# A change to a kernel

A Trainium2 kernel in raw Bass. Each change is traced through the code before it is run; then its result is given, and at the end why.

## The inputs

The reference program's inputs, by name, type and shape:

~~~text
x: float32 [12500, 16]
src: int32 [412500]
dst: int32 [412500]
edge_attr_8: float32 [412500, 8]
edge_weight1: float32 [412500, 1]
L0_gnn_edge_w: float32 [3, 8, 256]
L0_gnn_edge_b: float32 [3, 256]
L0_gnn_root_w: float32 [3, 16, 16]
L0_gnn_root_b: float32 [3, 16]
L0_gnn_bn_gamma: float32 [2, 16]
L0_gnn_bn_beta: float32 [2, 16]
L0_gnn_pred_w: float32 [16, 16]
L0_gnn_pred_b: float32 [16]
L1_gnn_W: float32 [16, 16]
L1_gnn_b: float32 [16]
~~~

## The kernel

This version passes the check below. Parts that the changes do not touch are left out, as marked.

~~~python
# ... lines 1 to 3 stand in the diff
from contextlib import ExitStack
F32, BF16, F16, I32 = mybir.dt.float32, mybir.dt.bfloat16, mybir.dt.float16, mybir.dt.int32
F32R = mybir.dt.float32r
ALU = mybir.AluOpType
ACT = mybir.ActivationFunctionType
AX = mybir.AxisListType
P = 128
N, D, EF, E, LAYERS = 12500, 16, 8, 412500, 3
FB = EF + 1
ROW = FB * D
ZONES = 4
NEAR = 25
NB = ZONES * NEAR
LANES = N // NB
DIGITS = P - LANES
NPAD = NB * P
T = 26
CHUNKS = 124
STREAM = T * CHUNKS
EPAD = P * STREAM
SLOTS = 2
GB = 5
# ... lines 26 to 37 stand in the diff
BANKS = 4
HEAD = 4
ROW_SLOTS = 5
W0, W1, W2 = 104, 64, 62
KEY_LOADS = 3
LOOK = 2 * GB
LOOKS = NB // LOOK
FOUND = GB * W2
PE_EDGES = TP_KEYS * P
FAR = 2.0 ** 90
BIG = 1.5e38
# ... lines 49 to 56 stand in the diff
        self.sem, self.n = sem, 0
def build(nc, io):
    ctx = ExitStack()
    def sb(name, shape, dt=F32):
        return ctx.enter_context(nc.sbuf_tensor(name, shape, dt))
    def sem(name):
        return Count(ctx.enter_context(nc.semaphore(name)))
    def slots(make, name, *a):
        return [make(f"{name}{s}", *a) for s in range(SLOTS)]
    with ctx:
        conv_table = nc.dram_tensor("conv_table", (NPAD, ROW), F32, kind="Internal").ap()
        max_table = nc.dram_tensor("max_table", (NPAD, D), F32, kind="Internal").ap()
        scanned = nc.dram_tensor("scanned", (EPAD, D), F32, kind="Internal").ap()
        key_rows = nc.dram_tensor("key_rows", (1 + DIGITS, CHUNKS, PE_EDGES), F16, kind="Internal").ap()
        key_pairs = key_rows[0, :, :].rearrange("(i s) e -> i (s e)", s=SLOTS)
        digit_pairs = key_rows[1:1 + DIGITS, :, :].rearrange("k (i s) e -> k i (s e)", s=SLOTS)
        conv_rows = conv_table.rearrange("(p b) c -> p b c", p=P)
        scanned_rows = scanned.rearrange("(p t) c -> p (t c)", p=P)
        src = sb("src", [P, STREAM], I32)
        same = sb("same", [P, STREAM], BF16)
        same_first = sb("same_first", [P, CHUNKS])
        x = sb("x_res", [P, NB, D])
        h = sb("h", [P, NB, D])
        agg = sb("agg", [P, NB, D])
        root = sb("root", [P, NB, D])
        tmp = sb("tmp", [P, NB, D])
        ident = sb("ident", [P, P])
# ... lines 84 to 89 left out
        ends_i = sb("ends_i", [P, NB], I32)
        rank = sb("rank", [P, 3, NB])
        rank_i = sb("rank_i", [P, NB], I32)
        node_id = sb("node_id", [P, NB])
# ... lines 94 to 96 left out
        edge_w = sb("edge_w", [LOT, PAIR * ROW])
        stat = sb("stat", [P, NB])
        stat2 = sb("stat2", [P, NB])
# ... lines 100 to 105 left out
        head_hi = sb("head_hi", [P, NB])
        row_i = sb("row_i", [D, 3, P], I32)
        row_m = sb("row_m", [D, 6, P])
        state = sb("state", [P, D])
        state_row = sb("state_row", [D, P])
        carry_row = sb("carry_row", [D, P])
        carry = sb("carry", [P, D + 1])
        carry_hi = sb("carry_hi", [P, NB, D])
        idx = slots(sb, "idx", [P, T], I32)
        G = slots(sb, "gathered", [P, T, ROW])
# ... lines 116 to 122 stand in the diff
        run_pair = sb("run_pair", [P, SLOTS, T, D])
        run = [run_pair[:, s, :, :] for s in range(SLOTS)]
        parts = [sb(f"part{k}", [P, ZONES * NEAR, D], F32R) for k in range(2)]
        zone_lane = sb("zone_lane", [P, ZONES])
        hot_line = sb("hot_line", [P, 2])
        key_pair = sb("key_pair", [P, SLOTS, PE_EDGES], F16)
        keys = [key_pair[:, s, :] for s in range(SLOTS)]
        apart = slots(sb, "apart", [P, PE_EDGES], F16)
        hot_key = slots(sb, "hot_key", [P, ZONES, PE_EDGES], F32R)
        xe = slots(sb, "xe", [P, 2 * LOT])
        xeT = sb("xeT", [LOT, P])
        dst = G[1][:, :, :].rearrange("p t c -> p (t c)")[:, 0:STREAM].bitcast(I32)
        pe_src, pe_tmp = (t[0:CHUNKS, :, :].rearrange("p b d -> p (b d)")[:, 0:PE_EDGES].bitcast(I32)
                          for t in (agg, tmp))
        hs = slots(sb, "hs", [P, P])
        hT = slots(sb, "hT", [P, P])
        rows = slots(sb, "rows", [P, GB, ROW])
# ... lines 140 to 153 left out
        scan = [r[:, :, :].rearrange("p b c -> p (b c)")[:, 0:D * T].rearrange("p (d t) -> p d t", t=T) for r in rows]
        pT = [ctx.enter_context(nc.psum_tensor(f"pT{s}", [P, 512], F32)) for s in range(SLOTS)]
        pY = [ctx.enter_context(nc.psum_tensor(f"pY{s}", [P, 3, 512], F32)) for s in range(SLOTS)]
        pE = [pY[0][:, 0, 0:PAIR * ROW], pY[0][:, 1, 0:PAIR * ROW], pT[0][:, P:P + PAIR * ROW]]
        pA = pT[1]
        pG = [b[:, 0:NEAR * D] for b in (pY[0][:, 2, :], pY[1][:, 0, :], pY[1][:, 1, :], pY[1][:, 2, :])]
# ... lines 160 to 165 left out
        s_free = slots(sem, "s_free")
        s_idx = slots(sem, "s_idx")
        s_run = slots(sem, "s_run")
        s_scan = slots(sem, "s_scan")
        s_flags = slots(sem, "s_flags")
        s_runfree = sem("s_runfree")
        s_step = sem("s_step")
# ... lines 173 to 179 left out
        s_hs = slots(sem, "s_hs")
        s_tr = slots(sem, "s_tr")
        s_hT = slots(sem, "s_hT")
        s_mm = slots(sem, "s_mm")
        s_rows = slots(sem, "s_rows")
        s_keys = sem("s_keys")
        s_hotk = slots(sem, "s_hotk")
        s_gath = sem("s_gath")
        s_pick = sem("s_pick")
# ... lines 189 to 193 left out
        s_pe_factors = sem("s_pe_factors")
        s_multiplied = sem("s_multiplied")
# ... lines 196 to 205 left out
        def gate(eng, who, s, value):
            eng.wait_ge(s.sem, value)
            if who == "pool":
                eng.sem_inc(tick[who].sem, 1)
        def bump(s, n=1):
            s.n += n
            return s.n
        first_loads = [(row_first, io["row_first"]), (rows_two, io["pieces"]), (counting, io["counting"]),
                       (node_id, io["node_id"])]
        node_loads = [(x, io["x"]), (ident, io["ident"]), (conv_w, io["conv_w"][0]), (root, io["digit_rows"])]
        dst_loads = [(dst, io["dst"])]
        loads = [(pe_src, io["pe_src"]), (src, io["src"]), (lanes, io["lanes"]),
# ... lines 218 to 225 left out
        bump(s_in, 16 * len(loads))
        IN_ALL = s_in.n
        FIRST_ALL = bump(s_first, 16 * len(first_loads))
        NODE_ALL = bump(s_x, 16 * len(node_loads))
        DST_ALL = bump(s_dst, 16 * len(dst_loads))
        def step(e, ins):
            ins.then_inc(s_step.sem, 1)
            s_step.n += 1
            e.wait_ge(s_step.sem, s_step.n)
        def tt(e, out, a, b, op):
            return e.tensor_tensor(out, a, b, op)
        INIT_ALL = 2 + 5 * SLOTS
        def vector_start(e):
            for s in range(SLOTS):
# ... lines 240 to 242 left out
                e.memset(pe_attr[s][:, :, :], 1.0).then_inc(s_init.sem, 1)
                e.memset(xe[s][:, :], 0.0).then_inc(s_init.sem, 1)
# ... lines 245 to 252 left out
        def whole_parts(e, out, of, by, middle):
            step(e, e.tensor_scalar(out, of, by, middle, ALU.mult, ALU.add))
            step(e, e.tensor_scalar(out, out, ROUND, None, ALU.add))
            step(e, e.tensor_scalar(out, out, ROUND, None, ALU.subtract))
        def vector_same(e):
# ... lines 258 to 260 left out
            firsts = same[:, :].rearrange("p (c t) -> p c t", t=T)[:, :, 0]
            step(e, e.tensor_copy(same_first[:, :], firsts))
            e.memset(firsts, 0.0).then_inc(s_init.sem, 1)
        def vector_masks(e):
            e.wait_ge(s_in.sem, IN_ALL)
            first, last, prev_last, next_first = (edge_i[:, k:k + 1] for k in range(4))
            tt(e, edge_m[:, 0:1], first, prev_last, ALU.is_equal)
            tt(e, edge_m[:, 1:2], first, last, ALU.is_equal)
            step(e, tt(e, edge_m[:, 2:3], next_first, last, ALU.is_equal))
            step(e, tt(e, edge_m[:, 3:4], edge_m[:, 1:2], edge_m[:, 2:3], ALU.mult))
            step(e, e.tensor_scalar(edge_m[:, 4:5], edge_m[:, 3:4], -1.0, 1.0, ALU.mult, ALU.add))
            whole_parts(e, edge_m[:, 0:1], first, 1.0 / NB, 0.5 / NB - 0.5)
            step(e, e.scalar_tensor_tensor(edge_m[:, 1:2], edge_m[:, 0:1], -float(NB), first, ALU.mult, ALU.add))
            step(e, e.tensor_scalar(head_lo[:, :], lanes[:, :], edge_m[:, 0:1], edge_m[:, 4:5],
                                    ALU.is_equal, ALU.mult))
            step(e, e.tensor_scalar(head_hi[:, :], lanes[:, 0:NB], edge_m[:, 1:2], None, ALU.is_equal))
            rf, rpl, rpf = (row_i[:, k, :] for k in range(3))
            tt(e, row_m[:, 0, :], rf, rpl, ALU.is_equal)
            step(e, tt(e, row_m[:, 1, :], rpf, rpl, ALU.is_equal))
            step(e, tt(e, row_m[:, 2, :], row_m[:, 0, :], row_m[:, 1, :], ALU.mult))
            e.tensor_scalar(row_m[:, 3, :], row_m[:, 0, :], BIG, -BIG, ALU.mult, ALU.add)
            step(e, e.tensor_scalar(row_m[:, 4, :], row_m[:, 2, :], BIG, -BIG, ALU.mult, ALU.add))
            whole = pe_tmp.bitcast(F32)
            whole_parts(e, whole, pe_src, 1.0 / NEAR, 0.5 / NEAR - 0.5)
            e.tensor_copy(apart[0][0:CHUNKS, :], whole).then_inc(s_v.sem, 1)
            step(e, e.scalar_tensor_tensor(pe_src, whole, -float(NEAR), pe_src, ALU.mult, ALU.add))
            e.tensor_scalar(keys[1][0:CHUNKS, :], pe_src, float(ZONES * ZONES), None, ALU.is_ge).then_inc(s_v.sem, 1)
            step(e, e.tensor_scalar(pe_tmp, pe_src, ZONES - 1, None, ALU.bitwise_and))
            e.tensor_copy(apart[1][0:CHUNKS, :], pe_tmp).then_inc(s_v.sem, 1)
            step(e, e.tensor_scalar(pe_src, pe_src, 2, ZONES - 1, ALU.logical_shift_right, ALU.bitwise_and))
            e.tensor_copy(keys[0][0:CHUNKS, :], pe_src).then_inc(s_v.sem, 1)
        on("vector")(vector_start)
        def masks_and_keys():
            on("vector")(vector_masks)
            v = s_v.n
            bump(s_v, 1 + DIGITS)
            def sync_keys(e):
                for k, (n, half) in enumerate(((0, apart[0]), (3, keys[1]), (1, apart[1]), (2, keys[0]))):
                    e.wait_ge(s_v.sem, v + k + 1)
                    e.dma_start(key_rows[n, :, :], half[0:CHUNKS, :]).then_inc(s_keys.sem, 16)
                e.wait_ge(s_keys.sem, 16 * (1 + DIGITS))
# ... lines 302 to 313 left out
        credits("dve", "vector", [s_pick] * BANKS)
        s_pick.n = BANKS
        credits("dve", "vector", [s_multiplied] * 2)
        s_multiplied.n = 2
# ... lines 318 to 324 left out
        def spread(t):
            return t.unsqueeze(2).to_broadcast([P, NB, D])
        def norm_relu():
            a0 = s_a.n
            bump(s_a)
            bump(s_v)
            v0 = s_v.n
            def vec(e):
                step(e, e.tensor_reduce(stat[:, :], x[:, :, :], AX.X, ALU.add))
                step(e, e.tensor_scalar(stat[:, :], stat[:, :], 1.0 / D, None, ALU.mult))
                step(e, tt(e, h[:, :, :], x[:, :, :], spread(stat[:, :]), ALU.subtract))
                step(e, tt(e, tmp[:, :, :], h[:, :, :], h[:, :, :], ALU.mult))
                step(e, e.tensor_reduce(stat2[:, :], tmp[:, :, :], AX.X, ALU.add))
                e.tensor_scalar(stat2[:, :], stat2[:, :], 1.0 / D, LN_EPS, ALU.mult,
# ... lines 339 to 341 left out
                step(e, tt(e, tmp[:, :, :], h[:, :, :], spread(stat2[:, :]), ALU.mult))
# ... lines 343 to 349 left out
        def publish_h():
            bump(s_v)
            on("vector")(lambda e: e.memset(sink[:, :], 0.0).then_inc(s_v.sem, 1))
        def node_product(weights, width, evacuate, wait_weights=None, h_ready=None):
            v_ready = s_v.n if h_ready is None else h_ready
            b = {k: [c.n for c in cs] for k, cs in
                 dict(hs=s_hs, tr=s_tr, hT=s_hT, mm=s_mm, rows=s_rows).items()}
            per_bank = 512 // width if width * GB > 512 else GB
            pieces = [(k, min(per_bank, GB - k)) for k in range(0, GB, per_bank)]
            it = GROUPS // SLOTS
            def act_stage(e, i, s):
                hf = h[:, :, :].rearrange("p b d -> p (b d)")
                e.copy(hs[s][:, 0:GB * D], hf[:, bass.ds((i * SLOTS + s) * GB * D, GB * D)]
                       ).then_inc(s_hs[s].sem, 1)
            def act_pair(e, i, more):
                for s in range(SLOTS):
# ... lines 366 to 369 left out
                    e.copy(hT[s][:, :], pT[s][:, 0:P]).then_inc(s_hT[s].sem, 1)
            def act(e):
# ... lines 372 to 375 left out
                with e.Fori(0, it - 1) as i:
# ... lines 377 to 379 left out
            def pe_turn(e, i, s):
                gate(e, "pe", s_hs[s], i + (b["hs"][s] + 1))
                e.transpose(pT[s][:, 0:P], hs[s][:, :], ident[:, :]).then_inc(s_tr[s].sem, 1)
            def pe_pair(e, i, more):
                for s in range(SLOTS):
# ... lines 385 to 388 left out
                    for n, (k, m) in enumerate(pieces):
                        ins = e.matmul(pY[s][:, n, 0:m * width], hT[s][:, :],
                                       weights[:, k * width:(k + m) * width], start=True, stop=True)
                    ins.then_inc(s_mm[s].sem, 1)
            def pe(e):
                if wait_weights is not None:
# ... lines 395 to 397 left out
                with e.Fori(0, it - 1) as i:
# ... lines 399 to 402 left out
            for cs in (s_hs, s_tr, s_hT, s_mm, s_rows):
                for c in cs:
                    bump(c, it)
        def table_product(wait_weights, h_ready):
            def evacuate(pieces, it, b):
                stored = [sem(f"s_store{len(programs['sync'])}_{r}") for r in range(ROW_SLOTS)]
                flat = root[:, :, :].rearrange("p b d -> p (b d)")
                def vec(e):
                    for g in range(GROUPS):
# ... lines 412 to 415 left out
                        for n, (k, m) in enumerate(pieces):
                            ps = pY[s][:, n, 0:m * CW].rearrange("p (b c) -> p b c", c=CW)
                            e.tensor_copy(row_slots[r][:, k:k + m, :], ps[:, :, 0:ROW])
                            ins = e.tensor_copy(flat[:, g * (GB * D) + k * D:g * (GB * D) + (k + m) * D].rearrange(
                                "p (b d) -> p b d", d=D), ps[:, :, ROW:CW])
                        ins.then_inc(s_rows[s].sem, 1)
# ... lines 422 to 432 left out
                bump(s_tab)
            node_product(conv_w, CW, evacuate, wait_weights, h_ready)
        def residual_product(weights):
            def evacuate(pieces, it, b):
                (k, m), = pieces
                flat = x[:, :, :].rearrange("p b d -> p (b d)")
                def vec(e):
                    with e.Fori(0, it) as i:
                        for s in range(SLOTS):
                            gate(e, "dve", s_mm[s], i + b["mm"][s] + 1)
                            there = flat[:, bass.ds((i * SLOTS + s) * GB * D, GB * D)]
                            e.tensor_tensor(there, there, pY[s][:, 0, 0:GB * D], ALU.add).then_inc(s_rows[s].sem, 1)
                on("vector")(vec)
            node_product(weights, D, evacuate)
        def pool_gather(name, table, width, steps, iters, ready):
            got = slots(sem, f"s_got_{name}")
            b_idx = [c.n for c in s_idx]
# ... lines 450 to 459 stand in the diff
                            ).then_inc(got[s].sem, 16)
            on("gpsimd")(pool)
            for c in s_free + s_idx:
                bump(c, iters)
            return got
        def node_gather(name, indices, table, width, ready, vec_group):
            b_free = [c.n for c in s_free]
            iters = GROUPS // SLOTS
            def act(e):
                e.wait_ge(s_ends.sem, 1)
                with e.Fori(0, iters) as i:
                    for s in range(SLOTS):
                        gate(e, "act", s_free[s], i + b_free[s])
# ... lines 473 to 479 stand in the diff
                    vec_group(e, i, s, last and s == SLOTS - 1)
            def vec(e):
                with e.Fori(0, iters - 1) as i:
                    vec_pair(e, i, False)
                vec_pair(e, iters - 1, True)
            on("vector")(vec)
        def load_keys(e, keyed, n):
            flat = key_pair[:, :, :].rearrange("p s e -> p (s e)")
            wide = P - 16
            for a, b in ((0, wide), (wide, LANES)):
                e.dma_start(flat[a:b, :], key_pairs[bass.ds(n, 1), :].to_broadcast([b - a, SLOTS * PE_EDGES])
# ... lines 491 to 510 stand in the diff
            e.sem_inc(s_hotk[s].sem, 1)
        def first_keys(name):
            keyed = sem(f"s_keyed_{name}")
            b_hotk = [c.n for c in s_hotk]
            def load(n):
                def sp(e):
                    if b_hotk[0] + n:
                        for s in range(SLOTS):
                            e.wait_ge(s_hotk[s].sem, b_hotk[s] + n)
                    load_keys(e, keyed, n)
                on("sync")(sp)
            load(0)
            return keyed, lambda: load(1)
        def first_hots(keyed, tp):
            b_gath, b_abs = s_gath.n, s_abs.n
            def act(e):
# ... lines 527 to 540 stand in the diff
            b_gath, b_pick, b_xt, b_xeT, b_prod, b_abs = (
                c.n for c in (s_gath, s_pick, s_xt, s_xeT, s_prod, s_abs))
# ... lines 543 to 553 stand in the diff
            def sp_body(e, i, more_keys, more_attr):
                if more_attr:
                    gate(e, "sp", s_factors, i * SLOTS + (b_fac + SLOTS))
                    load_attr(e, i + 1)
                if more_keys:
                    for s in range(SLOTS):
                        gate(e, "sp", s_hotk[s], i + (b_hotk[s] + 2))
                    load_keys(e, keyed, i + 2)
                for s in range(SLOTS):
                    gate(e, "sp", s_run[s], i + b_run[s] + 1)
                e.dma_start(scanned_rows[:, bass.ds(i * (SLOTS * T * D), SLOTS * T * D)],
# ... lines 565 to 567 left out
            def sp(e):
                for s in range(SLOTS):
                    e.wait_ge(s_free[s].sem, b_free[s])
                load_attr(e, 0)
                with e.Fori(0, iters - 2) as i:
                    sp_body(e, i, True, True)
                sp_body(e, iters - 2, False, True)
                sp_body(e, iters - 1, False, False)
# ... lines 576 to 590 stand in the diff
                                       start=(z == 0 and k == 0), stop=(z == ZONES - 1 and k == 1))
                ins.then_inc(s_gath.sem, 1)
# ... lines 593 to 613 stand in the diff
                pe_turn(e, c1, 0)
# ... lines 615 to 621 stand in the diff
                    for j in range(2):
                        pe_step(e, c2, j)
                pe_turn(e, c1, 1)
                if c2 is not None:
                    for j in range(2, HEAD):
                        pe_step(e, c2, j)
                pe_product(e, c1, 1)
            rows_taken = [c.n for c in s_rows]
            def pe(e):
                e.wait_ge(s_v.sem, v_parts)
                for s in range(SLOTS):
                    e.wait_ge(s_rows[s].sem, rows_taken[s])
# ... lines 634 to 643 stand in the diff
                if is_max:
                    return
                gate(e, "act", s_xt, number(c) * 2 + (half + 1 + b_xt))
# ... lines 647 to 670 stand in the diff
            def act_body(e, c, c1, c3):
                act_turn(e, c1, 0)
                act_factors(e, c1)
# ... lines 674 to 721 stand in the diff
                    return marks[0]
                def need(k):
# ... lines 724 to 730 stand in the diff
                        if c2 is not None:
# ... lines 732 to 738 stand in the diff
                                                       same_first[:, bass.ds(n, 1)], msg[:, :, 0], by, join))
                def flat(t):
                    return t[:, :, :].rearrange("p d t -> p (d t)")
# ... lines 742 to 781 stand in the diff
                need(m_f)
                gate(e, "dve", s_flags[s], i + (b_flags[s] + 1))
                gate(e, "dve", s_run[s], i + b_run[s])
                e.tensor_tensor_scan(flat(scan[s]), flat(flags[s]), flat(msg), 0.0,
                                     ALU.add if is_max else ALU.mult,
                                     ALU.max if is_max else ALU.add).then_inc(s_scan[s].sem, 1)
# ... lines 788 to 818 stand in the diff
            for cc in s_run + [s_runfree] + s_hotk + s_scan + s_flags:
                bump(cc, iters)
            bump(s_abs, CHUNKS * ZONES * 2)
# ... lines 822 to 828 stand in the diff
                bump(s_prod, 2 * TILES * CHUNKS)
                bump(s_pe_factors, CHUNKS)
        def parts_of_h():
            v = bump(s_v)
            def vec(e):
                step(e, e.tensor_copy(parts[0][0:LANES, :, :], h[0:LANES, :, :]))
                step(e, tt(e, tmp[0:LANES, :, :], h[0:LANES, :, :], parts[0][0:LANES, :, :].bitcast(F32), ALU.subtract))
                e.tensor_copy(parts[1][0:LANES, :, :], tmp[0:LANES, :, :]).then_inc(s_v.sem, 1)
            on("vector")(vec)
            return v
        def hand_over_vec():
            v = bump(s_v)
            on("vector")(lambda e: e.memset(sink[:, :], 0.0).then_inc(s_v.sem, 1))
            return v
        def last_of(e, level, width, cols):
            r = rank[:, level, cols]
            step(e, e.tensor_scalar(r, r, -1.0, 0.0, ALU.add, ALU.max))
            if level:
                step(e, e.scalar_tensor_tensor(r, rank[:, level - 1, cols], float(width), r, ALU.mult, ALU.add))
        def compare(e, entries, nodes_of, out):
# ... lines 849 to 851 left out
            step(e, tt(e, hit, entries, nodes_of.unsqueeze(2).to_broadcast(shape), ALU.is_le))
# ... lines 853 to 855 left out
        def look_digits(e):
            step(e, e.tensor_scalar(rows_high, rows_two, 7, 7, ALU.logical_shift_right, ALU.logical_shift_left))
            step(e, e.tensor_scalar(rows_low, rows_two, P - 1, None, ALU.bitwise_and))
            for part, half in zip(digits, (rows_high, rows_low)):
                tt(e, part[:, 0:W1], half[:, 0:W1], half[:, W1:2 * W1], ALU.subtract)
            e.memset(digits[0][:, W1:W1 + 1], 0.0)
            step(e, e.memset(digits[1][:, W1:W1 + 1], 1.0))
            for g in range(LOOKS):
                ins = e.tensor_scalar(row_level[:, g:g + 1], row_first[:, 0:1], -float(g * LOOK), None, ALU.add)
            step(e, ins)
# ... lines 866 to 869 left out
        def look_product(e, g):
# ... lines 871 to 873 left out
            for b in range(LOOK):
                bank, at = look_banks[g % 2 * 2 + b // GB], b % GB
                for k, part in enumerate(digits):
                    ins = e.matmul(bank[:, at, :], ahead[g % 2][:, b * P:(b + 1) * P], part[:, :],
                                   start=(k == 0), stop=(k == 1))
            ins.then_inc(s_look.sem, 1)
# ... lines 880 to 902 left out
        def look_gathers():
            def pool(e):
                for b in range(NB):
# ... lines 906 to 911 left out
                    e.indirect_dma_start(
                        out=found[b // GB][:, b % GB, :], out_offset=None,
                        in_=io["dst"].rearrange("p (k w) -> (p k) w", w=W2),
                        in_offset=bass.IndirectOffsetOnAxis(ap=rank_i[:, b:b + 1], axis=0)
                    ).then_inc(s_found[b // GB].sem, 16)
            on("gpsimd")(pool)
        def look_ends(groups):
            def vec(e):
# ... lines 920 to 924 left out
                if groups[-1] == GROUPS - 1:
                    last_of(e, 2, W2, slice(0, NB))
                    e.tensor_copy(ends_i[:, :], rank[:, 2, :]).then_inc(s_ends.sem, 1)
            on("vector")(vec)
        def nodes(name, is_max, normed=False):
            run_last = run[(CHUNKS - 1) % SLOTS]
            run_v = s_run[(CHUNKS - 1) % SLOTS].n
            tab = s_tab.n
            p0, v0 = s_p.n, s_v.n
            bump(s_p, 3)
            bump(s_v, 3)
            def vec_carry(e):
                e.wait_ge(s_run[(CHUNKS - 1) % SLOTS].sem, run_v)
                e.tensor_copy(state[:, :], run_last[:, T - 1, :]).then_inc(s_v.sem, 1)
                e.wait_ge(s_p.sem, p0 + 1)
                step(e, e.memset(state_row[:, 0:1], -BIG if is_max else 0.0))
                if is_max:
                    step(e, tt(e, state_row[:, 1:P], pT[0][0:D, 0:P - 1], row_m[:, 0, 1:P], ALU.mult))
                    step(e, tt(e, state_row[:, 1:P], state_row[:, 1:P], row_m[:, 3, 1:P], ALU.add))
                    step(e, e.tensor_tensor_scan(carry_row[:, :], row_m[:, 4, :], state_row[:, :], -BIG,
                                                 ALU.add, ALU.max))
                else:
                    step(e, tt(e, state_row[:, 1:P], pT[0][0:D, 0:P - 1], row_m[:, 0, 1:P], ALU.mult))
                    step(e, e.tensor_tensor_scan(carry_row[:, :], row_m[:, 2, :], state_row[:, :], 0.0,
                                                 ALU.mult, ALU.add))
                e.memset(sink[:, :], 0.0).then_inc(s_v.sem, 1)
                e.wait_ge(s_p.sem, p0 + 2)
                step(e, e.tensor_copy(carry[:, 0:D], pT[1][:, 0:D]))
                e.tensor_tensor(carry_hi[:, :, :], head_hi[:, :].unsqueeze(2).to_broadcast([P, NB, D]),
                                carry[:, 0:D].unsqueeze(1).to_broadcast([P, NB, D]),
                                ALU.mult).then_inc(s_v.sem, 1)
            on("vector")(vec_carry)
            rows_b = [c.n for c in s_rows]
            def pe(e):
                e.wait_ge(s_v.sem, v0 + 1)
                e.transpose(pT[0][0:D, 0:P], state[:, :], ident[:, :]).then_inc(s_p.sem, 1)
                e.wait_ge(s_v.sem, v0 + 2)
                e.transpose(pT[1][:, 0:D], carry_row[:, :], ident[0:D, 0:D]).then_inc(s_p.sem, 1)
# ... lines 963 to 966 left out
                w = NB * D // 4
# ... lines 968 to 970 left out
                e.matmul(pY[0][:, 2, 0:NB], head_lo[:, :], head_hi[:, :], start=True, stop=True
                         ).then_inc(s_p.sem, 1)
            on("tensor")(pe)
            def vec_join(e):
                e.wait_ge(s_p.sem, p0 + 3)
                w = NB * D // 4
                if is_max:
                    tflat = tmp[:, :, :].rearrange("p b d -> p (b d)")
                    step(e, e.tensor_scalar(stat[:, :], pY[0][:, 2, 0:NB], BIG, -BIG, ALU.mult, ALU.add))
                    for k in range(4):
                        ins = e.tensor_copy(tflat[:, k * w:(k + 1) * w], pY[k // 2][:, k % 2, 0:w])
                    step(e, ins)
                    step(e, tt(e, tmp[:, :, :], tmp[:, :, :], spread(stat[:, :]), ALU.add))
                else:
                    flat = root[:, :, :].rearrange("p b d -> p (b d)")
                    for k in range(4):
                        ins = tt(e, flat[:, k * w:(k + 1) * w], flat[:, k * w:(k + 1) * w],
                                 pY[k // 2][:, k % 2, 0:w], ALU.add)
                    step(e, ins)
# ... lines 990 to 993 left out
            joined, by = (tmp, ALU.max) if is_max else (root, ALU.add)
            def group_of(t, i, s):
                flat = t[:, :, :].rearrange("p b d -> p (b d)")
                return flat[:, bass.ds((i * SLOTS + s) * GB * D, GB * D)].rearrange("p (b d) -> p b d", d=D)
            def chunk(e, i, s, last):
                tt(e, group_of(whole, i, s), G[s][:, 0:GB, 0:D], group_of(joined, i, s), by
# ... lines 1000 to 1058 left out
        for layer in range(LAYERS):
# ... lines 1060 to 1063 left out
            if layer == 0:
# ... lines 1065 to 1069 left out
                keyed, second_keys = first_keys("conv0")
# ... lines 1071 to 1084 left out
            keyed, second_keys = first_keys(f"after{layer}")
# ... lines 1086 to 1136 left out
def kernel(**inputs):
# ... lines 1138 to 1144 left out
    def diagonal(n, blocks, width, bias, deep=P):
# ... lines 1146 to 1152 left out
    first, last = dst[:, 0], dst[:, -1]
# ... lines 1154 to 1171 left out
    near = np.arange(NEAR)
# ... lines 1173 to 1208 left out
    got = _run(nc, [arrays], core_ids=[0]).results[0]["out"]
    return np.asarray(got).reshape(NPAD, D)[:N]
~~~

## The check

Each version is built for the chip and then run in the instruction-level simulator with its race detector on. The run must end, and the outputs must be finite and agree with the reference within bounds. A version can fail by a data race, a semaphore race, a deadlock, NaN or inf, wrong values, a read of memory that it has not written, or a refusal by the build. The simulator fills memory that was never written with NaN and refuses most reads of bytes that still belong to an earlier tile.

## Change 1, to the kernel above

~~~diff
--- before.py
+++ after.py
@@ -1,3 +1,4 @@
+import itertools
 import numpy as np
 import concourse.bass as bass
 from concourse import mybir
@@ -26,12 +27,12 @@
 GROUPS = NB // GB
 CW = ROW + D
 PER_BANK = 512 // CW
-TP_CONV, TP_MAX = 11, 12
-TP_KEYS = max(TP_CONV, TP_MAX)
-TH = -(-TP_CONV // 2)
-LOTS = ((0, TH), (TH, TP_CONV))
+TP_CONV, TP_MAX = ((11, 11), (11, 12)), ((12, 12), (12, 12))
+TP_KEYS = max(sum(TP_CONV + TP_MAX, ()))
+TH = 6
+LOTS = {tp: ((0, TH), (TH, tp)) for tp in sum(TP_CONV, ())}
 PAIR = 2
-PIECES = [[(k, min(PAIR, b - a - k)) for k in range(0, b - a, PAIR)] for a, b in LOTS]
+PIECES = {tp: [[(k, min(PAIR, b - a - k)) for k in range(0, b - a, PAIR)] for a, b in lots] for tp, lots in LOTS.items()}
 TILES = 3
 DEEP = PAIR * D
 LOT = TILES * DEEP
@@ -49,8 +50,8 @@
 ROUND = 1.5 * 2.0 ** 23
 LN_EPS = BN_EPS = 1e-5
 assert EPAD >= E and E > (P - 1) * STREAM and GROUPS * GB == NB and GROUPS % SLOTS == 0
-assert CHUNKS % SLOTS == 0 and CHUNKS <= P and LANES * NB == N and DIGITS == 3 and NEAR <= 2 * ZONES * ZONES
-assert all(len(p) == TILES for p in PIECES) and TH == PAIR * TILES and LOT + PAIR * ROW <= 512 and TP_MAX * D <= 2 * LOT and TP_CONV >= HEAD + 7 and PE_EDGES <= NB * D
+assert CHUNKS % (2 * SLOTS) == 0 and CHUNKS <= P and LANES * NB == N and DIGITS == 3 and NEAR <= 2 * ZONES * ZONES
+assert all(len(p) == TILES for lots in PIECES.values() for p in lots) and TH == PAIR * TILES and LOT + PAIR * ROW <= 512 and TP_KEYS * D <= 2 * LOT and min(sum(TP_CONV, ())) >= HEAD + 7 and PE_EDGES <= NB * D
 assert W0 * W1 * W2 == EPAD and LOOKS * LOOK == NB and W0 <= P and GB * (W1 + 1) <= 512
 class Count:
     def __init__(self, sem):
@@ -116,7 +117,7 @@
         attr_pair = sb("attr_pair", [P, SLOTS * T * EF])
         attr = [attr_pair[:, s * T * EF:(s + 1) * T * EF].rearrange("p (t f) -> p t f", f=EF) for s in range(SLOTS)]
         attr1 = [attr_pair[:, s * T:(s + 1) * T] for s in range(SLOTS)]
-        pe_attr = slots(sb, "pe_attr", [P, TP_CONV, FB])
+        pe_attr = slots(sb, "pe_attr", [P, TP_KEYS, FB])
         msg_flat = sb("msg", [P, 448])
         msg = msg_flat[:, 0:D * T].rearrange("p (d t) -> p d t", t=T)
         flags = slots(sb, "flags", [P, D, T], BF16)
@@ -450,10 +451,10 @@
             def pool(e):
                 for c, v in ready:
                     e.wait_ge(c.sem, v)
-                with e.Fori(0, iters) as i:
-                    for s in range(SLOTS):
-                        gate(e, "pool", s_idx[s], i + (b_idx[s] + 1))
-                        for t in range(steps):
+                with e.Fori(0, iters // len(steps)) as k:
+                    for q, s in itertools.product(range(len(steps)), range(SLOTS)):
+                        gate(e, "pool", s_idx[s], k * len(steps) + (q + b_idx[s] + 1))
+                        for t in range(steps[q][s]):
                             e.indirect_dma_start(
                                 out=G[s][:, t, 0:width], out_offset=None, in_=table[:, :],
                                 in_offset=bass.IndirectOffsetOnAxis(ap=idx[s][:, t:t + 1], axis=0)
@@ -473,7 +474,7 @@
                         e.copy(idx[s][:, 0:GB], indices[:, bass.ds((i * SLOTS + s) * GB, GB)]
                                ).then_inc(s_idx[s].sem, 1)
             on("scalar")(act)
-            got = pool_gather(name, table, width, GB, iters, ready)
+            got = pool_gather(name, table, width, [[GB] * SLOTS], iters, ready)
             def vec_pair(e, i, last):
                 for s in range(SLOTS):
                     gate(e, "dve", got[s], (i + 1) * (16 * GB))
@@ -491,20 +492,21 @@
                             ).then_inc(keyed.sem, 16)
             e.dma_start(flat[LANES:P, :], digit_pairs[:, bass.ds(n, 1), :].rearrange("k i c -> k (i c)")
                         ).then_inc(keyed.sem, 16)
-        def hot_zones(e, n, s, zones, b_abs, tp):
+        def hot_zones(e, n, s, zones, b_abs, tp, between=lambda: None):
             at = n * (2 * ZONES) + (b_abs + zones[0] * 2)
             cols = slice((TP_KEYS - tp) * P, PE_EDGES)
             gate(e, "act", s_abs, at)
             for k, z in enumerate(zones):
                 e.activation(apart[k][:, cols], keys[s][:, cols], ACT.Abs, bias=zone_lane[:, z:z + 1]
                              ).then_inc(s_abs.sem, 1)
+            between()
             gate(e, "act", s_abs, at + 2)
             for k, z in enumerate(zones):
                 e.activation(hot_key[s][:, z, cols], apart[k][:, cols], ACT.Relu, bias=hot_line[:, 1:2],
                              scale=hot_line[:, 0:1]).then_inc(s_abs.sem, 1)
-        def hots_begin(e, keyed, i, s, b_abs, tp):
+        def hots_begin(e, keyed, i, s, b_abs, tp, between=lambda: None):
             gate(e, "act", keyed, i * (16 * KEY_LOADS) + 16 * KEY_LOADS)
-            hot_zones(e, i * SLOTS + s, s, (0, 1), b_abs, tp)
+            hot_zones(e, i * SLOTS + s, s, (0, 1), b_abs, tp, between)
         def hots_end(e, i, s, b_abs, tp):
             hot_zones(e, i * SLOTS + s, s, (2, 3), b_abs, tp)
             gate(e, "act", s_abs, (i * SLOTS + s) * (2 * ZONES) + (b_abs + 2 * ZONES))
@@ -527,14 +529,15 @@
                 if b_gath:
                     e.wait_ge(s_gath.sem, b_gath)
                 for s in range(SLOTS):
-                    hots_begin(e, keyed, 0, s, b_abs, tp)
-                    hots_end(e, 0, s, b_abs, tp)
+                    hots_begin(e, keyed, 0, s, b_abs, tp[0][s])
+                    hots_end(e, 0, s, b_abs, tp[0][s])
             on("scalar")(act)
         def edges(name, table, width, attr_dram, attr_width, ready, is_max, v_parts, keyed):
             tp = TP_MAX if is_max else TP_CONV
-            tg = T - tp
+            tg = [[T - k for k in pair] for pair in tp]
             iters = CHUNKS // SLOTS
-            first, last = (0, 0), (iters - 1, 1)
+            rounds = iters // 2
+            first, last = (0, 0, 0), (rounds - 1, 1, 1)
             b_free, b_run, b_hotk = ([c.n for c in cs] for cs in (s_free, s_run, s_hotk))
             b_rf = s_runfree.n
             b_scan, b_flags = ([c.n for c in cs] for cs in (s_scan, s_flags))
@@ -543,11 +546,20 @@
             b_fac, b_pefac, b_mul = s_factors.n, s_pe_factors.n, s_multiplied.n
             loaded = sem(f"s_attr_{name}")
             stored = sem(f"s_stored_{name}")
-            def after(c):
-                i, s = c
-                return (i, 1) if s == 0 else (i + 1, 0)
+            def turn(c):
+                return c[0] * 2 + c[1]
+            def later(c):
+                k, q, s = c
+                return (k, 1, s) if q == 0 else (k + 1, 0, s)
             def number(c):
-                return c[0] * SLOTS + c[1]
+                return turn(c) * SLOTS + c[2]
+            def near_of(c):
+                return tg[c[1]][c[2]]
+            def far_of(c):
+                return tp[c[1]][c[2]]
+            def picked(c):
+                k, q, s = c
+                return k * sum(sum(tp, ())) + sum(sum(tp[0:q], ())) + sum(tp[q][0:s])
             pair = SLOTS * T * attr_width
             def load_attr(e, i):
                 e.dma_start(attr_pair[:, 0:pair], attr_dram[:, bass.ds(i * pair, pair)]).then_inc(loaded.sem, 16)
@@ -576,15 +588,16 @@
                 e.sem_inc(s_tab.sem, 1)
             on("sync")(sp)
             bump(s_tab)
-            def since_bank(j):
+            def since_bank(c, j):
                 if j >= BANKS:
                     return BANKS
-                return tp + j - max(k for k in range(tp) if k % BANKS == j)
+                before = tp[c[1]][0] if c[2] else tp[1 - c[1]][1]
+                return before + j - max(k for k in range(before) if k % BANKS == j)
             def pe_step(e, c, j):
-                i, s = c
+                s = c[2]
                 bank = j % BANKS
-                at = (TP_KEYS - tp + j) * P
-                gate(e, "pe", s_pick, number(c) * tp + (b_pick + j - since_bank(j) + 1))
+                at = (TP_KEYS - far_of(c) + j) * P
+                gate(e, "pe", s_pick, picked(c) + (b_pick + j - since_bank(c, j) + 1))
                 for z in range(ZONES):
                     for k, part in enumerate(parts):
                         ins = e.matmul(pG[bank], hot_key[s][:, z, at:at + P], part[:, z * NEAR:(z + 1) * NEAR, :],
@@ -593,21 +606,21 @@
             def pe_turn(e, c, half):
                 if is_max:
                     return
-                a, b = LOTS[half]
-                gate(e, "pe", s_pick, number(c) * tp + (b + b_pick))
+                a, b = LOTS[far_of(c)][half]
+                gate(e, "pe", s_pick, picked(c) + (b + b_pick))
                 gate(e, "pe", s_multiplied, number(c) * 2 + (half + b_mul))
-                e.transpose(pT[0][0:LOT, 0:P], xe[c[1]][:, half * LOT:(half + 1) * LOT], ident[:, :]
+                e.transpose(pT[0][0:LOT, 0:P], xe[c[2]][:, half * LOT:(half + 1) * LOT], ident[:, :]
                             ).then_inc(s_xt.sem, 1)
             def pe_product(e, c, half):
                 if is_max:
                     return
                 gate(e, "pe", s_xeT, number(c) * 2 + (half + 1 + b_xeT))
-                for q, (k, m) in enumerate(PIECES[half]):
+                for q, (k, m) in enumerate(PIECES[far_of(c)][half]):
                     rows_of = slice(q * DEEP, (q + 1) * DEEP)
                     e.matmul(pE[q][:, 0:m * ROW], xeT[rows_of, :], edge_w[rows_of, 0:m * ROW],
                              start=True, stop=True).then_inc(s_prod.sem, 1)
             def pe_hots(e, c):
-                gate(e, "pe", s_hotk[c[1]], c[0] + (b_hotk[c[1]] + 1))
+                gate(e, "pe", s_hotk[c[2]], turn(c) + (b_hotk[c[2]] + 1))
             def pe_body(e, c1, c2):
                 for j in range(HEAD, HEAD + 5):
                     pe_step(e, c1, j)
@@ -615,7 +628,7 @@
                 for j in range(HEAD + 5, HEAD + 7):
                     pe_step(e, c1, j)
                 pe_product(e, c1, 0)
-                for j in range(HEAD + 7, tp):
+                for j in range(HEAD + 7, far_of(c1)):
                     pe_step(e, c1, j)
                 if c2 is not None:
                     pe_hots(e, c2)
@@ -634,10 +647,14 @@
                 pe_hots(e, first)
                 for j in range(HEAD):
                     pe_step(e, first, j)
-                pe_body(e, first, (0, 1))
-                with e.Fori(0, iters - 1) as i:
-                    pe_body(e, (i, 1), (i + 1, 0))
-                    pe_body(e, (i + 1, 0), (i + 1, 1))
+                pe_body(e, first, (0, 0, 1))
+                with e.Fori(0, rounds - 1) as k:
+                    for q in range(2):
+                        a, b = (k, q, 1), later((k, q, 0))
+                        pe_body(e, a, b)
+                        pe_body(e, b, later(a))
+                pe_body(e, (rounds - 1, 0, 1), (rounds - 1, 1, 0))
+                pe_body(e, (rounds - 1, 1, 0), last)
                 pe_body(e, last, None)
             on("tensor")(pe)
             def act_turn(e, c, half):
@@ -647,24 +664,24 @@
                 gate(e, "act", s_prod, number(c) * (2 * TILES) + (TILES * half + b_prod))
                 e.copy(xeT[:, :], pT[0][0:LOT, 0:P]).then_inc(s_xeT.sem, 1)
             def act_factors(e, c):
-                i, s = c
+                i, s = turn(c), c[2]
                 gate(e, "act", loaded, i * 16 + 16)
                 if is_max:
                     gate(e, "act", s_multiplied, number(c) + b_mul)
                     e.copy(pA[:, 0:T], attr1[s]).then_inc(s_factors.sem, 1)
                 else:
                     gate(e, "act", s_multiplied, number(c) * 2 + (b_mul - 1))
-                    e.copy(pe_attr[s][:, :, 0:EF], attr[s][:, tg:T, :]).then_inc(s_pe_factors.sem, 1)
+                    e.copy(pe_attr[s][:, 0:far_of(c), 0:EF], attr[s][:, near_of(c):T, :]).then_inc(s_pe_factors.sem, 1)
                     gate(e, "act", s_multiplied, number(c) * 2 + b_mul)
-                    e.copy(pA[:, 0:tg * EF], attr[s][:, 0:tg, :].rearrange("p t f -> p (t f)")
+                    e.copy(pA[:, 0:near_of(c) * EF], attr[s][:, 0:near_of(c), :].rearrange("p t f -> p (t f)")
                            ).then_inc(s_factors.sem, 1)
             def act_flags(e, c):
-                i, s = c
+                i, s = turn(c), c[2]
                 gate(e, "act", s_scan[s], i + b_scan[s])
                 e.copy(flags[s][:, :, :], same[:, bass.ds(number(c) * T, T)].unsqueeze(1).to_broadcast([P, D, T])
                        ).then_inc(s_flags[s].sem, 1)
             def act_store(e, c):
-                i, s = c
+                i, s = turn(c), c[2]
                 gate(e, "act", s_scan[s], i + (b_scan[s] + 1))
                 gate(e, "act", s_runfree, i + b_rf)
                 e.copy(run[s][:, :, :], scan[s][:, :, :].rearrange("p d t -> p t d")).then_inc(s_run[s].sem, 1)
@@ -674,48 +691,53 @@
                 act_flags(e, c1)
                 if c is not None:
                     act_store(e, c)
-                if c3 is not None:
-                    gate(e, "act", s_gath, number(c1) * tp + (tp + b_gath))
-                    hots_begin(e, keyed, *c3, b_abs, tp)
-                act_turn(e, c1, 1)
-                if c3 is not None:
-                    hots_end(e, *c3, b_abs, tp)
+                if c3 is None:
+                    act_turn(e, c1, 1)
+                else:
+                    gate(e, "act", s_gath, picked(c1) + (far_of(c1) + b_gath))
+                    hots_begin(e, keyed, turn(c3), c3[2], b_abs, far_of(c3),
+                               lambda: act_turn(e, c1, 1))
+                    hots_end(e, turn(c3), c3[2], b_abs, far_of(c3))
             def act(e):
                 e.wait_ge(s_init.sem, INIT_ALL + is_max)
-                act_body(e, None, (0, 0), (1, 0))
-                act_body(e, (0, 0), (0, 1), (1, 1))
-                with e.Fori(1, iters - 1) as i:
-                    act_body(e, (i - 1, 1), (i, 0), (i + 1, 0))
-                    act_body(e, (i, 0), (i, 1), (i + 1, 1))
-                act_body(e, (iters - 2, 1), (iters - 1, 0), None)
-                act_body(e, (iters - 1, 0), last, None)
+                act_body(e, None, (0, 0, 0), (0, 1, 0))
+                act_body(e, (0, 0, 0), (0, 0, 1), (0, 1, 1))
+                with e.Fori(0, rounds - 1) as k:
+                    for q in range(2):
+                        a = later((k, q, 0))
+                        b = later((k, q, 1))
+                        act_body(e, (k, q, 1), a, later(a))
+                        act_body(e, a, b, later(b))
+                act_body(e, (rounds - 1, 0, 1), (rounds - 1, 1, 0), None)
+                act_body(e, (rounds - 1, 1, 0), last, None)
                 act_store(e, last)
             on("scalar")(act)
             def pick(e, c, j):
-                i, s = c
-                gate(e, "dve", s_gath, number(c) * tp + (b_gath + j + 1))
+                s = c[2]
+                gate(e, "dve", s_gath, picked(c) + (b_gath + j + 1))
                 at = j * D
                 e.tensor_reduce(xe[s][:, at:at + D], pG[j % BANKS].rearrange("p (r d) -> p d r", d=D),
                                 AX.X, ALU.max).then_inc(s_pick.sem, 1)
             MARKS = 3 if is_max else 4
             base = [0]
             def lot_product(e, c, half):
-                i, s = c
+                s = c[2]
                 if half == 0:
                     gate(e, "dve", s_pe_factors, number(c) + (b_pefac + 1))
                 gate(e, "dve", s_prod, number(c) * (2 * TILES) + (TILES * half + TILES + b_prod))
                 g4 = G[s][:, :, :].rearrange("p t (d f) -> p t d f", f=FB)
-                for q, (k, m) in enumerate(PIECES[half]):
-                    at = LOTS[half][0] + k
-                    ins = tt(e, g4[:, tg + at:tg + at + m, :, :],
+                for q, (k, m) in enumerate(PIECES[far_of(c)][half]):
+                    at = LOTS[far_of(c)][half][0] + k
+                    ins = tt(e, g4[:, near_of(c) + at:near_of(c) + at + m, :, :],
                              pE[q][:, 0:m * ROW].rearrange("p (t d f) -> p t d f", d=D, f=FB),
                              pe_attr[s][:, at:at + m, :].unsqueeze(2).to_broadcast([P, m, D, FB]), ALU.mult)
                 ins.then_inc(s_multiplied.sem, 1)
             def body(e, c, c1, c2, got):
-                i, s = c
+                i, s = turn(c), c[2]
                 n = number(c)
                 marks = [0]
                 g = G[s]
+                near, far = near_of(c), far_of(c)
                 def mark(ins):
                     ins.then_inc(s_step.sem, 1)
                     marks[0] += 1
@@ -724,7 +746,7 @@
                     gate(e, "dve", s_step, n * MARKS + (base[0] + k))
                 def next_picks(*js):
                     for j in js:
-                        if c1 is not None and j < tp:
+                        if c1 is not None and j < far_of(c1):
                             pick(e, c1, j)
                 def head_picks(*js):
                     for j in js:
@@ -732,7 +754,7 @@
                             pick(e, c2, j)
                 def pool_columns_read():
                     if c2 is not None:
-                        indices(e, (i + 1, s))
+                        indices(e, later(c))
                 def first_row():
                     by, join = (ALU.add, ALU.max) if is_max else (ALU.mult, ALU.add)
                     return mark(e.scalar_tensor_tensor(msg[:, :, 0], scan[1 - s][:, :, T - 1],
@@ -742,40 +764,44 @@
                 def rows_of(a, b):
                     return msg[:, :, a:b].rearrange("p d t -> p t d")
                 gate(e, "dve", s_factors, n + (b_fac + 1))
-                gate(e, "dve", got[s], i * (16 * tg) + 16 * tg)
+                gate(e, "dve", got[s], c[0] * (16 * (tg[0][s] + tg[1][s])) + 16 * sum(tg[q][s] for q in range(c[1] + 1)))
                 if is_max:
                     by = pA[:, 0:T].unsqueeze(2).to_broadcast([P, T, D])
-                    m_g = mark(tt(e, rows_of(0, tg), g[:, 0:tg, 0:D], by[:, 0:tg, :], ALU.mult))
+                    m_g = mark(tt(e, rows_of(0, near), g[:, 0:near, 0:D], by[:, 0:near, :], ALU.mult))
                     next_picks(2)
                     need(m_g)
                     pool_columns_read()
                     next_picks(3, 4)
-                    gate(e, "dve", s_pick, n * tp + (tp + b_pick))
-                    m_p = mark(tt(e, rows_of(tg, T), xe[s][:, 0:tp * D].rearrange("p (t d) -> p t d", d=D),
-                                  by[:, tg:T, :], ALU.mult))
+                    gate(e, "dve", s_pick, picked(c) + (far + b_pick))
+                    m_p = mark(tt(e, rows_of(near, T), xe[s][:, 0:far * D].rearrange("p (t d) -> p t d", d=D),
+                                  by[:, near:T, :], ALU.mult))
                     next_picks(5)
                     need(m_p)
                     e.sem_inc(s_multiplied.sem, 1)
                 else:
                     g4 = g[:, :, :].rearrange("p t (d f) -> p t d f", f=FB)
-                    factors = pA[:, 0:tg * EF].rearrange("p (t f) -> p t f", f=EF)
+                    factors = pA[:, 0:near * EF].rearrange("p (t f) -> p t f", f=EF)
                     def total(a, b):
                         return mark(e.tensor_reduce(
                             rows_of(a, b), g[:, a:b, :].rearrange("p t (d f) -> p t d f", f=FB), AX.X, ALU.add))
-                    m_g = mark(tt(e, g4[:, 0:tg, :, 0:EF], g4[:, 0:tg, :, 0:EF],
-                                  factors.unsqueeze(2).to_broadcast([P, tg, D, EF]), ALU.mult))
+                    m_g = mark(tt(e, g4[:, 0:near, :, 0:EF], g4[:, 0:near, :, 0:EF],
+                                  factors.unsqueeze(2).to_broadcast([P, near, D, EF]), ALU.mult))
                     next_picks(2)
                     need(m_g)
-                    m_tg = total(0, tg)
+                    m_tg = total(0, near)
                     next_picks(3)
                     need(m_tg)
-                    pool_columns_read()
+                    wider = c2 is not None and near_of(c2) > near
+                    if not wider:
+                        pool_columns_read()
                     next_picks(4)
                     lot_product(e, c, 1)
                     next_picks(5)
                     gate(e, "dve", s_multiplied, n * 2 + (b_mul + 2))
-                    m_tp = total(tg, T)
+                    m_tp = total(near, T)
                     need(m_tp)
+                    if wider:
+                        pool_columns_read()
                 e.sem_inc(s_free[s].sem, 1)
                 m_f = first_row()
                 next_picks(6)
@@ -788,31 +814,36 @@
                 next_picks(7, 8, 9)
                 if not is_max and c1 is not None:
                     lot_product(e, c1, 0)
-                next_picks(*range(10, tp))
+                next_picks(*range(10, TP_KEYS))
                 head_picks(0, 1)
                 gate(e, "dve", s_scan[s], i + (b_scan[s] + 1))
                 assert marks[0] == MARKS
             got = pool_gather(name, table, width, tg, iters, ready)
             def indices(e, c):
-                i, s = c
-                return e.tensor_scalar(idx[s][:, 0:tg], src[:, bass.ds(number(c) * T, tg)],
+                s = c[2]
+                return e.tensor_scalar(idx[s][:, 0:near_of(c)], src[:, bass.ds(number(c) * T, near_of(c))],
                                        0.0, None, ALU.add).then_inc(s_idx[s].sem, 1)
             def vec(e):
                 for s in range(SLOTS):
                     e.wait_ge(s_free[s].sem, b_free[s])
-                indices(e, (0, 0))
-                indices(e, (0, 1))
-                for j in range(tp):
-                    pick(e, (0, 0), j)
+                indices(e, first)
+                indices(e, (0, 0, 1))
+                for j in range(far_of(first)):
+                    pick(e, first, j)
                     if j == 9 and not is_max:
                         lot_product(e, first, 0)
                 for j in range(2):
-                    pick(e, (0, 1), j)
+                    pick(e, (0, 0, 1), j)
                 base[0] = s_step.n
-                with e.Fori(0, iters - 1) as i:
-                    body(e, (i, 0), (i, 1), (i + 1, 0), got)
-                    body(e, (i, 1), (i + 1, 0), (i + 1, 1), got)
-                body(e, (iters - 1, 0), last, None, got)
+                with e.Fori(0, rounds - 1) as k:
+                    for q in range(2):
+                        a, b = (k, q, 0), (k, q, 1)
+                        body(e, a, b, later(a), got)
+                        body(e, b, later(a), later(b), got)
+                for a, b in (((rounds - 1, 0, 0), (rounds - 1, 0, 1)),):
+                    body(e, a, b, later(a), got)
+                    body(e, b, later(a), later(b), got)
+                body(e, (rounds - 1, 1, 0), last, None, got)
                 body(e, last, None, None, got)
                 s_step.n += MARKS * CHUNKS
             on("vector")(vec)
@@ -822,7 +853,7 @@
             bump(s_factors, CHUNKS)
             bump(s_multiplied, CHUNKS if is_max else 2 * CHUNKS)
             for cc in (s_gath, s_pick):
-                bump(cc, CHUNKS * tp)
+                bump(cc, rounds * sum(sum(tp, ())))
             if not is_max:
                 for cc in (s_xt, s_xeT):
                     bump(cc, 2 * CHUNKS)
~~~

### Trace

1. The hunks, in order.
 - `itertools` is imported. `TP_CONV` and `TP_MAX` become 2x2 tables by turn parity and slot, and `LOTS` and `PIECES` become dicts.
 - The asserts change, and `pe_attr` widens from 11 to 12 columns.
 - `pool_gather` takes `steps[q][s]` and loops in rounds. `node_gather` passes `[[GB] * SLOTS]`.
 - `hot_zones` and `hots_begin` gain `between`, and `first_hots` uses `tp[0][s]`.
 - Chunk names become `(k, q, s)` with `turn`, `later`, `number`, `near_of`, `far_of` and `picked`. `since_bank` takes `c`.
 - The PE, ACT and DVE loops run in rounds. `act_turn(e, c1, 1)` moves between the Abs and Relu pairs.
 - The `got` gate is rewritten, and `pool_columns_read` moves when `wider`. The bumps of `s_gath` and `s_pick` change.

2. Constants. `sum(TP_CONV + TP_MAX, ())` is (11,11,11,12,12,12,12,12), so `TP_KEYS` is 12. `LOTS[11]` is (0,6),(6,11) and `LOTS[12]` is (0,6),(6,12). The pieces are 2,2,2 / 2,2,1 and 2,2,2 / 2,2,2, three each. LOT is 96, and 12*16 = 192 <= 192. min 11 >= 11, and 124 % 4 = 0. With iters 62, rounds is 31. `pe_attr` grows by 36 bytes per slot, 72 bytes in all. The asserts hold.

3. Loop coverage.
 - DVE: k = 0..29 with q = 0,1 covers turns 0..59, the printed tuple covers turn 60 `(30,0,*)`, and the last two bodies cover turn 61.
 - ACT: c1 for slots 0 and 1 runs over turns 1..60 in the loop, with turn 0 before and turn 61 after. c3 reaches at most (30,1,s), made from `later((30,0,s))`.
 - PE: first, then pairs (k,q,1),(next,0) up to turn 60 slot 0, then (30,0,1), (30,1,0) and last. All 124 chunks appear once, in order, on all three.

4. Pool counts. The Pool gate is `k * len(steps) + (q + b_idx[s] + 1)`, which is turn + 1. DVE issues one `s_idx` increment per turn and slot. For conv, tg is [[15,15],[15,14]]. Slot 1 at (0,0) waits for 240, at (0,1) for 240+224 = 464, and at (1,0) for 464+240 = 704. Pool adds 16 per gather, 15 then 14 per slot 1 turn, so each wait is the full count. Could a later turn's gathers fill an earlier wait? Their `s_idx` increment comes from `pool_columns_read`, after that body's `got` gate, so no. For the node gather, len 1 gives k + 1, as before.

5. Pick counts. `picked` for conv is 45k + {0,11 | 22,33}, and the next round starts at 45, which matches 33+12. The bumps are 31*45 = 1395, and 31*48 = 1488 for max.

6. Is a PSUM bank refilled too early?
 - `since_bank(c, j)` with before 11 gives 3,3,3,7 for j = 0..3, that is predecessors 8,9,10,7. With before 12 it gives 4 for each, predecessors 8..11.
 - `before` for slot 1 is `tp[q][0]`, 11. For (k,1,0) it is `tp[0][1]`, 11, and for (k+1,0,0) it is `tp[1][1]`, 12. Those are the true predecessors.
 - At a phase start the formula assumes 12, and both tables end in 12. With the initial credit of 4 the gates are 1..4, already met. The gate therefore names exactly the last reader of each bank.

7. Column sets in G. Chunk (k,1,1) has near 14, so its PE part occupies G[1] column 14. The next slot 1 chunk gathers into 0..14. Could Pool overwrite column 14 while DVE still uses it? Here `wider` is 15 > 14, true. `indices` is then issued after `need(m_tp)`, which waits for `total(near, T)` to read the column. In the 15 to 14 direction, `lot_product` writes column 14 for the later chunk only in the next slot's body, after both totals of this chunk were waited for. Gathers cover 0..13 and lots 14..25, so they are disjoint. The other transitions have equal near.

8. The key columns. Chunk (0,1,1) uses `at = 0*P + j*P`, and the others `P + j*P`. `hots_begin` for c3 takes `far_of(c3)`, so the hot columns of block 0 are written for the same chunk whose PE steps read them. Does ACT overwrite `hot_key[s]` while PE reads it? c3 shares the slot of c1, and the gate is `picked(c1) + far_of(c1) + b_gath`, all steps of c1. Closed.

9. Stale columns of `xe[1]`. Pick 11 of (k,1,1) writes columns 176..191, and at the next slot 1 chunk with 11 picks the half 1 transpose still reads them. They are finite. The last piece has m = 1 and multiplies rows 64..95 with `edge_w[..., 0:ROW]`. The lines that build `edge_w` are left out. The two-edge layout with a host `diagonal` implies a zero block there. The rewrite of 176..191 follows `lot_product(c,1)` of the earlier chunk, hence its transpose.

10. PE and DVE with the twelfth step in conv. PE does steps 9 and 10, `pe_product(c1,0)`, step 11 (needs pick 7), then c2's steps 0 and 1 (picks 8 and 9 at most), `pe_turn(c1,1)` (needs all 12 picks), then steps 2 and 3 (step 3 needs pick 11). DVE does picks 7,8,9, `lot_product(c1,0)`, picks 10 and 11, then head picks 0 and 1 of c2. Step 11 waits for nothing after pick 7, so DVE gets pick 11, then PE passes the turn. No cycle.

11. The moved `act_turn`. ACT waits for `s_xt` of half 1 before the Relus. PE reaches that transpose after `pe_hots(c2)`, whose keys ACT finished in its previous body. The picks and product it needs depend on `act_turn(c1,0)`, factors and flags, issued earlier. The Relu keeps its `s_abs` gate at+2, and `between` touches only xeT and pT[0]. No cycle or hazard appears.

12. Factors. `pe_attr[s][:, 0:far]` takes `attr[s][:, near:T]`, equal lengths. The gate `number*2 + b_mul - 1` means lot half 0 of the previous chunk, which follows both halves two chunks earlier, so the slot is free. `pA` gets at most 15*8 = 120 columns. For 12, the lot ends at 14+6+6 = 26. `pE[2]` spans 128..415 of one bank, and its turns stay gated by `s_multiplied`, `s_xeT` and `s_prod`. DVE marks stay at 4 per chunk on both branches of `wider`.

13. Weighing. Every count follows the uneven table, and no fault was followed to an end. The riskiest new access is the gather into G[1] column 14 after a 14-column chunk, closed by `if wider: pool_columns_read()` after `need(m_tp)`. The unseen host and call lines leave a small remainder. The forecast is a pass.

Verdict before the run: it passes the check (chance of passing: 88 in 100).

### Result

The version passed the check. It also gave the right result on a Trainium2 chip.

## Why change 1 passed

A near version failed with a data race:

~~~text
RaceCondition: Single-core race (core 0)
WRITE(gathered1) without proper synchronization with prior op READ(gathered1) which is DVE instruction #404, but this WRITE is only synchronized with DVE instructions through #398. The current op is SDMA packets on SWDGE queue 0 (qPoolDynamic) engines 0,1,2,3,4,5,6,7,8,9,10,11,12,13,14,15 (#188 on engine 0).
Prior Instruction I-4879 : DVE TensorReduce wait:S[s_multiplied]>=R[DVE_tmp_4876] out=[dt.float32@msg_set+14:[[448, 128], [1, 12], [26, 16]]] in=[dt.float32@gathered1_set+2016:[[3744, 128], [9, 192], [1, 9]]] op=AluOpType.add axis=AxisListType.X  update:S[s_step]++1
[cut]
~~~

From that version to this one:

~~~diff
--- before.py
+++ after.py
@@ -792,5 +792,7 @@
                     next_picks(3)
                     need(m_tg)
-                    pool_columns_read()
+                    wider = c2 is not None and near_of(c2) > near
+                    if not wider:
+                        pool_columns_read()
                     next_picks(4)
                     lot_product(e, c, 1)
@@ -799,4 +801,6 @@
                     m_tp = total(near, T)
                     need(m_tp)
+                    if wider:
+                        pool_columns_read()
                 e.sem_inc(s_free[s].sem, 1)
                 m_f = first_row()
~~~

The easiest break is column 14 of `G[1]`. Conv uses `((11, 11), (11, 12))` with T = 26, so slot 1 alternates between 15 and 14 gathered columns. Chunk `(k, 1, 1)` keeps column 14 for a PE edge, while the next slot 1 chunk gathers into 0 to 14.

Once the loop runs, Pool's gathers wait only on `s_idx`, which for every turn after the first `indices` raises inside `pool_columns_read()`. In the near version that call followed only `need(m_tg)`, before `m_tp = total(near, T)` had read column 14.

The message names this pair. The DVE TensorReduce I-4879 reads `gathered1` from element 2016 = 14 * 144 and writes 12 columns of `msg` from column 14. The SWDGE write is synchronised with DVE only through #398, and the read is #404.

This version sets `wider` when the next chunk of the slot gathers more (15 > 14) and calls `pool_columns_read()` only after `need(m_tp)`. The index write's increment then follows the completed read. Where `near` stays equal or shrinks, the early call is safe, because the new gathers stay below the columns that `total(near, T)` reads. The earlier kernel was protected by its constant `tg` of 15: gathers wrote 0 to 14 and the late total read 15 to 25.

The rule, from code and message: a released gather range must hold no column still to be read.

The trace in hindsight. The forecast was right. Step 7 decided it: it asked whether Pool could overwrite column 14 and closed the question with `wider` and the call of `pool_columns_read()` after `need(m_tp)`, the lines by which the near version differs. One statement in step 8 is too narrow: every conv chunk `(k, 1, 1)`, not only `(0, 1, 1)`, and every max chunk has 12 PE columns and so reads from `j * P`. Its conclusion stands, because `hots_begin` takes `far_of(c3)` and `pe_step` takes `far_of(c)` for the same chunk. The recounts hold: waits 240, 464, 704; pick totals 1395 and 1488; bank distances 3, 3, 3, 7 and 4; PE's step 11 needing pick 7.

Step 9 rested on left-out lines: the zero block of `edge_w` for the stale columns 176 to 191 was inferred from the two-edge layout. The simulator and chip results settle that doubt for this version's output, as well as the deadlock questions of steps 10 and 11.

To carry over. When a fixed split of a shared buffer becomes uneven from turn to turn, compare the next turn's write range with the ranges the current turn has yet to read. Check that the semaphore increment releasing the writer follows the completed last read wherever the next range is wider.
